# A change to a kernel

A Trainium2 kernel in Tile. Each change is traced through the code before it is run; then its result is given, and at the end why.

## The reference

~~~python
import numpy as np
import jax
import jax.numpy as jnp
def _softmax(x, axis=-1):
    return jax.nn.softmax(x, axis=axis)
def _gelu(x):
    return jax.nn.gelu(x, approximate=True)
def _silu(x):
    return jax.nn.silu(x)
def _sigmoid(x):
    return jax.nn.sigmoid(x)
def _layernorm(x, axis=-1, eps=1e-05):
    m = jnp.mean(x, axis=axis, keepdims=True)
    v = jnp.var(x, axis=axis, keepdims=True)
    return (x - m) / jnp.sqrt(v + eps)
def _scatter_add(tgt, idx, src, axis=0):
    return tgt.at[idx].add(src)
def _segment_sum(src, seg, n):
    return jax.ops.segment_sum(src, seg, n)
kernel_name = 'mk_gnn_preln_d1_gnn_r8_42dbf4'
def setup_inputs(seed: int=0):
    np.random.seed(seed)
    _w = jnp.asarray
    def _rec_inputs():
        import jax
        import jax.numpy as jnp
        _gk = jax.random.key(seed)
        x = -0.0003713 + 1 * jax.random.normal(jax.random.fold_in(_gk, 1), (12500, 128), jnp.float32)
        src = jax.random.randint(jax.random.fold_in(_gk, 2), (200000,), 0, 12500, jnp.int32)
        dst = jax.random.randint(jax.random.fold_in(_gk, 3), (200000,), 0, 12500, jnp.int32)
        _o = jnp.argsort(dst, stable=True)
        src = src[_o]
        dst = dst[_o]
        edge_weight = jax.random.uniform(jax.random.fold_in(_gk, 12), (200000,), jnp.float32, 0.0, 0.999999)
        return (x, src, dst, edge_weight)
    x, src, dst, edge_weight = _rec_inputs()
    def _L0_gnn_setup():
        import jax
        import jax.numpy as jnp
        import numpy as np
        N = 12500
        D = 128
        M = 200000
        TOPK = 16
        DECAY_LAMBDA = 1.0
        key = jax.random.key(seed)
        ks = jax.random.split(key, 7)
        scale = 1.0 / np.sqrt(D)
        return {'node_feats': jax.random.normal(ks[0], (N, D), jnp.float32), 'edge_index': jax.random.randint(ks[1], (2, M), 0, N, dtype=jnp.int64), 'edge_dt': jax.random.uniform(ks[2], (M,), jnp.float32), 'W_self': jax.random.normal(ks[3], (D, D), jnp.float32) * scale, 'W_msg': jax.random.normal(ks[4], (D, D), jnp.float32) * scale, 'W_Q': jax.random.normal(ks[5], (D, D), jnp.float32) * scale, 'W_K': jax.random.normal(ks[6], (D, D), jnp.float32) * scale}
    _L0_gnn_all = _L0_gnn_setup()
    _L0_gnn_in = {k: v for k, v in _L0_gnn_all.items() if k in ('W_self', 'W_msg', 'W_Q', 'W_K')}
    del _L0_gnn_all
    return {'x': x, 'src': src, 'dst': dst, 'edge_weight': edge_weight, 'L0_gnn_W_self': _L0_gnn_in['W_self'], 'L0_gnn_W_msg': _L0_gnn_in['W_msg'], 'L0_gnn_W_Q': _L0_gnn_in['W_Q'], 'L0_gnn_W_K': _L0_gnn_in['W_K']}
def reference(x, src, dst, edge_weight, L0_gnn_W_self, L0_gnn_W_msg, L0_gnn_W_Q, L0_gnn_W_K):
    import jax
    import jax.numpy as jnp
    def _L0_gnn_ref(node_feats, edge_index, edge_dt, W_self, W_msg, W_Q, W_K):
        import jax
        import jax.numpy as jnp
        import numpy as np
        N = 12500
        D = 128
        M = 200000
        TOPK = 16
        DECAY_LAMBDA = 1.0
        n, d = node_feats.shape
        src, dst = (edge_index[0], edge_index[1])
        Qv = node_feats @ W_Q.T
        Ku = node_feats @ W_K.T
        score = jnp.einsum('md,md->m', Qv[dst], Ku[src]) * (1.0 / np.sqrt(d))
        score = score * jnp.exp(-DECAY_LAMBDA * edge_dt)
        order = jnp.lexsort((-score, dst))
        dst_s = dst[order]
        src_s = src[order]
        score_s = score[order]
        seg_start = jnp.searchsorted(dst_s, dst_s, side='left')
        rank = jnp.arange(dst_s.shape[0]) - seg_start
        keep = rank < TOPK
        neg_inf = jnp.float32(-jnp.inf)
        score_m = jnp.where(keep, score_s, neg_inf)
        seg_max = jax.ops.segment_max(score_m, dst_s, num_segments=n, indices_are_sorted=True)
        w = jnp.where(keep, jnp.exp(score_m - seg_max[dst_s]), 0.0)
        denom = jax.ops.segment_sum(w, dst_s, num_segments=n, indices_are_sorted=True)
        alpha = w / jnp.where(denom[dst_s] > 0, denom[dst_s], 1.0)
        msgs = node_feats[src_s] @ W_msg.T
        agg = jax.ops.segment_sum(alpha[:, None] * msgs, dst_s, num_segments=n, indices_are_sorted=True)
        return jax.nn.relu(node_feats @ W_self.T + agg)
    edge_index = jnp.stack([src, dst])
    h = jnp.maximum(_layernorm(x, axis=-1), 0.0)
    x = x + _L0_gnn_ref(h, edge_index, edge_weight, L0_gnn_W_self, L0_gnn_W_msg, L0_gnn_W_Q, L0_gnn_W_K)
    return x
_drawn_inputs = setup_inputs
def setup_inputs(seed=0):
    import zlib
    import numpy as np
    out = dict(_drawn_inputs(seed))
    spreads = {}
    factors = {}
    for name, (base, spread) in spreads.items():
        noise = np.random.default_rng([zlib.crc32(name.encode()), seed]).standard_normal(out[name].shape)
        drawn = base * np.exp(spread * noise) if base else spread * noise
        out[name] = jnp.asarray(drawn.astype(out[name].dtype))
    for name, factor in factors.items():
        out[name] = (out[name] * factor).astype(out[name].dtype)
    return out
~~~

## The kernel

This version passes the check below. Parts that the changes do not touch are left out, as marked.

~~~python
import math
from contextlib import ExitStack
import concourse.bass as bass
import concourse.tile as tile
from concourse import mybir
from concourse.bass import ds
from concourse.masks import make_identity
from concourse._compat import with_exitstack
F32 = mybir.dt.float32
BF16 = mybir.dt.bfloat16
I32 = mybir.dt.int32
U32 = mybir.dt.uint32
U8 = mybir.dt.uint8
AF = mybir.ActivationFunctionType
OP = mybir.AluOpType
AX = mybir.AxisListType
SP = mybir.EngineType.SP
ACT = mybir.EngineType.Activation
PSUM = bass.MemoryType.PSUM
P = 128
TOPK = 16
# ... lines 22 to 24 left out
GC = 12
NQ = 4
QC = GC // NQ
QN = P // NQ
SQ = 32
HALO = 64
QE = QC * P
HW = QE + HALO
WB = -(-HW // P)
CPR = 14
GPR = 2
MID = QN // 2 - 1
BIG = 2.0 ** 110
CUT = -(2.0 ** 75)
LOW = -(2.0 ** 126)
# ... lines 40 to 52 stand in the diff
BT = BN // P
REACH = 64
MQ = REACH + QN // 2
MA = 2 * REACH + QN
def largest_divisor(n, most):
    return max(d for d in range(1, most + 1) if n % d == 0)
def bc(ap, n):
    return ap.unsqueeze(2).to_broadcast([ap.shape[0], ap.shape[1], n])
# ... lines 61 to 63 left out
def gnn_layer(
# ... lines 65 to 67 left out
    src: bass.AP,
# ... lines 69 to 75 left out
):
    nc = tc.nc
    N, D = x.shape
    (M,) = src.shape
    assert D == P and N >= BN and M < 1 << 24
    NT = -(-N // P)
    LAST = N - (NT - 1) * P
    CH = -(-M // P)
    G = -(-CH // GC)
    U = NQ * G
    NL = N * QE // M
    assert NL * M == N * QE
    NB = -(-N // BN)
    assert (CH - GC * (G - 1)) % QC == 0
    UV = -(-M // QE)
    RW = CPR * P
    RR = -(-CH // CPR)
    RF = M // RW
    REM = M - RF * RW
    assert RR <= P and RF > 1 and (REM == 0 or REM >= P)
    CW = max(GC * (G + 1), RR * CPR)
    DW = GPR * GC * P
    DR = -(-G // GPR)
    DL = HALO + DW + P
    DF = M // DW
    DK = DF if M > DF * DW else DF - 1
    NW = GPR * NQ
    assert DR <= P and DK > 1 and DK * DW + P <= M and DK == DR - 1
    RG, FG = 4, 2
    assert DR * GPR % RG == 0
    const = ctx.enter_context(tc.tile_pool(name="const", bufs=1))
    dram = ctx.enter_context(tc.tile_pool(name="dram", bufs=1, space=bass.MemoryType.DRAM))
    psum = ctx.enter_context(tc.tile_pool(name="psum", bufs=1, space=PSUM))
    h_tab = dram.tile([N, D], F32, name="h_tab")
# ... lines 110 to 115 stand in the diff
    ones = const.tile([P, 1], F32, name="ones")
    nvec = const.tile([P, 1], F32, name="nvec")
    nmod = const.tile([P, 1], F32, name="nmod")
    apart = const.tile([2 * NQ + 1, P], BF16, name="apart")
    rels = [const.tile([2 * NQ + 1, RG * HW], BF16, name=f"rels{i}") for i in range(2)]
    qh = [const.tile([P, NQ * QN], F32, name=f"qh{i}") for i in range(QB)]
    wt = [const.tile([P, WB * P], F32, name=f"wt{i}") for i in range(2)]
    wT = [const.tile([P, WB * P], F32, name=f"wT{i}") for i in range(2)]
    acc = [psum.tile([P, 2, P], F32, name=f"acc{k}") for k in range(2)]
    a_qk = const.tile([P, P], F32, name="a_qk")
    wselfT = const.tile([P, P], F32, name="wselfT")
    wmsgT = const.tile([P, P], F32, name="wmsgT")
    idx_all = const.tile([P, CW], I32, name="idx_all")
    row_i = const.tile([1, U], I32, name="row_i")
    any_i = const.tile([1, 1], I32, name="any_i")
# ... lines 131 to 142 stand in the diff
            T[g]["hs"] = rows_pool.tile([P, GC, D], F32, name="hs", bufs=HB)
        for j in range(j0, j1):
            d = nc.gpsimd.indirect_dma_start(
                out=T[g]["hs"][:, j, :], out_offset=None, in_=table[0:N, :],
                in_offset=bass.IndirectOffsetOnAxis(ap=index(j), axis=0))
        return d
    AT_ONCE = 32
    SYNC = mybir.DependencyInfo(mybir.DependencyClass.Sync, mybir.DependencyReason.DATA)
    pe = {}
    def gathers_begun(gs, table, after=None):
        for g in gs:
            d = gather(g, 0, 1, lambda j: idx_all[:, GC * g + j:GC * g + j + 1], table)
            if after is not None:
                tc.add_manual_dep(d.ins, after.ins.name, SYNC, reason="behind a step of x's norms")
            gather(g, 1, own[g], lambda j: idx_all[:, GC * g + j:GC * g + j + 1], table)
    def mm(*args, **how):
        pe["last"] = nc.tensor.matmul(*args, **how)
# ... lines 160 to 166 stand in the diff
            if t == 3:
                between()
            nc.vector.bn_stats(st[:, t, :], rows[:, t, :])
        (m0, v0), (m1, v1) = ((st[:, :, k], st[:, :, k + 1]) for k in (1, 4))
        sm = pool.tile([rows.shape[0], n], F32, bufs=1, name=f"sm{name}")
        dm = pool.tile([rows.shape[0], n], F32, bufs=1, name=f"dm{name}")
        rs = pool.tile([rows.shape[0], n], F32, bufs=1, name=f"rs{name}")
        nc.vector.tensor_sub(dm, m0, m1)
        nc.vector.tensor_add(sm, m0, m1)
        nc.vector.scalar_tensor_tensor(dm, dm, D / 4.0, dm, op0=OP.mult, op1=OP.mult)
        nc.vector.tensor_add(rs, v0, v1)
        nc.vector.tensor_add(rs, rs, dm)
        nc.vector.tensor_scalar(rs, rs, 1.0 / D, EPS, op0=OP.mult, op1=OP.add)
# ... lines 180 to 182 left out
    def normed(rows, n0, n1, rs, sm):
        if n0 == 0:
            nc.vector.reciprocal(rs, rs)
            nc.vector.scalar_tensor_tensor(sm, sm, -0.5, rs, op0=OP.mult, op1=OP.mult)
        for t in range(n0, n1):
            norms.append(nc.scalar.activation(rows[:, t, :], rows[:, t, :], AF.Relu, bias=sm[:, t:t + 1],
                                              scale=rs[:, t:t + 1]))
    def raw_stats(g):
        T[g]["raw"] = row_stats(rows_pool, T[g]["hs"], own[g], f"r{g % 2}")
    def raw_normed(g):
        normed(T[g]["hs"], 0, own[g], *T[g]["raw"])
    B = [{} for _ in range(NB)]
    tiles_of = lambda b: -(-(min(N, BN * (b + 1)) - BN * b) // P)
    def block_loaded(into, table, b):
        n = min(N, BN * (b + 1)) - BN * b
        full = n // P
        if full:
            nc.sync.dma_start(into[:, 0:full, :],
                              table[BN * b:BN * b + P * full, :].rearrange("(t p) d -> p t d", p=P))
        if n > P * full:
            nc.sync.dma_start(into[0:n - P * full, full, :], table[BN * b + P * full:BN * b + n, :])
    def load_h(b, table=h_tab):
        B[b]["hb"] = hb = rows_pool.tile([P, BT, D], F32, name="hb", bufs=2)
        if BN * (b + 1) > N:
            nc.vector.memset(hb, 0.0)
        block_loaded(hb, table, b)
# ... lines 209 to 211 left out
    HP = largest_divisor(N, P)
    HT = N // HP
    sizes, left = [], HT
    for n in (5, 10, 20, 25, 25, 15):
        sizes.append(min(n, left))
        left -= sizes[-1]
    sizes = [n for n in sizes + [left] if n]
    cuts = [(a, b) for a, b in ((0, HP - HP % 16), (HP - HP % 16, HP)) if a < b]
    by_part = lambda a: a[0:N, :].rearrange("(p t) d -> p t d", t=HT)
    with tc.tile_pool(name="edges", bufs=1) as ep, ExitStack() as stage:
# ... lines 222 to 228 stand in the diff
        row = ep.tile([1, 2, U + 1], F32, name="row")
        line = ep.tile([1, UV], F32, name="line")
        ws = [ep.tile([P, P], F32, name=f"w{k}_sb") for k in range(4)]
        def sixteens(a, b):
            m = b - (b - a) % 16
            return [(p, q) for p, q in ((a, m), (m, b)) if p < q]
        def load_rows(t, a):
            for p0, p1 in sixteens(0, RF):
                nc.sync.dma_start(t[p0:p1, 0:RW], a[p0 * RW:p1 * RW].rearrange("(p c) -> p c", c=RW))
            if REM:
                nc.sync.dma_start(t[RF:RF + 1, 0:REM], a[RF * RW:M].rearrange("(p c) -> p c", p=1))
                nc.sync.dma_start(t[RF:RF + 1, REM:RW], a[0:RW - REM].rearrange("(p c) -> p c", p=1))
        def to_columns(rows, lo, put):
            for j0 in range(0, CPR, 4):
                j1 = min(j0 + 4, CPR)
                pt = bank("t", 2)
                for j in range(j0, j1):
                    nc.tensor.transpose(pt[:, (j - j0) * RR:(j - j0 + 1) * RR],
                                        rows[:, lo + j * P:lo + (j + 1) * P], ident[0:RR, 0:RR])
                put(lambda t: t[:, j0:j1, :],
                    pt[:, 0:(j1 - j0) * RR].rearrange("e (j p) -> e j p", p=RR))
        first_i = ep.tile([P, AHEAD], I32, name="first_i")
        nc.sync.dma_start(first_i, src[0:AHEAD * P].rearrange("(c p) -> p c", p=P))
        load_rows(src_r, src)
        nc.sync.dma_start(b_i[:, 1:UV], bass.AP(dst.tensor, dst.offset + QE - 1, [[QE, 1], [QE, UV - 1]]))
        make_identity(nc, ident)
# ... lines 255 to 257 left out
        nc.gpsimd.memset(dst_r[0:1, 0:HALO], -1)
        nc.gpsimd.iota(line, pattern=[[NL, UV]], base=0, channel_multiplier=0,
                       allow_small_or_imprecise_dtypes=True)
        def load_dst():
            nc.sync.dma_start(dst_r[0:1, HALO:DL], dst[0:DW + P].rearrange("(p c) -> p c", p=1))
            for p0, p1 in sixteens(1, DK):
                nc.sync.dma_start(dst_r[p0:p1, :],
                                  bass.AP(dst.tensor, dst.offset + p0 * DW - HALO, [[DW, p1 - p0], [1, DL]]))
            nc.sync.dma_start(dst_r[DK:DK + 1, 0:HALO + M - DK * DW],
                              dst[DK * DW - HALO:M].rearrange("(p c) -> p c", p=1))
        xs, t = [], 0
        for i, n in enumerate(sizes):
            xg = prep.tile([HP, n, D], F32, name=f"xg{i}")
# ... lines 271 to 289 left out
        src_f = src_r.bitcast(F32)[:, 0:RW]
# ... lines 291 to 306 left out
        first, count = row[:, 0, 0:U], row[:, 1, 0:U]
# ... lines 308 to 312 left out
        def lanes_made():
# ... lines 314 to 325 left out
            of_part = form[:, 0:2 * NQ].rearrange("p (k c) -> p k c", c=2)
            nc.vector.tensor_scalar(of_part[:, :, 0], lane, mid, 2.0 * BIG, op0=OP.mult, op1=OP.mult)
            nc.vector.tensor_scalar(of_part[:, :, 1], lane, -BIG, None, op0=OP.mult)
            nc.vector.scalar_tensor_tensor(form[:, 2 * NQ:2 * NQ + 1], mid, -BIG, mid, op0=OP.mult, op1=OP.mult)
        def firsts_made():
            nc.vector.tensor_scalar(row[:, 0, 1:UV], b_i[:, 1:UV], 1.0, None, op0=OP.add)
            nc.vector.tensor_sub(count, row[:, 0, 1:U + 1], first)
            nc.vector.tensor_copy(row_i, first)
            nc.vector.tensor_sub(line, row[:, 0, 0:UV], line)
        def nears_begun():
            gathers_begun((5,), x, nc.scalar.copy(dst_f, dst_r))
            for w in range(NW):
                c = HALO + QE * w
                nc.vector.tensor_scalar(near[:, w, :], dst_f[:, c:c + HW], dst_f[:, c - 1:c], float(MID + 1),
                                        op0=OP.subtract, op1=OP.subtract)
        def nears_made():
            nc.vector.tensor_scalar(near, near, -float(MID + 1), float(MID + 1), op0=OP.max, op1=OP.min)
        ahead = {1: lanes_made, 2: firsts_made}
        def between(i):
            if i in ahead:
                ahead[i]()
            finish(i)
        for i in range(len(xs)):
            if i + 1 < len(xs):
                stat[i + 1] = row_stats(prep, xs[i + 1][2], sizes[i + 1], f"x{i + 1}", lambda: between(i))
# ... lines 351 to 356 left out
        gathers_begun((RAW,), h_tab)
# ... lines 358 to 360 left out
        nc.tensor.transpose(pw[:, P:2 * P], ws[2], ident)
        nc.tensor.transpose(pw[:, 2 * P:3 * P], ws[3], ident)
        raw_normed(0)
        nc.scalar.mul(a_qk, pw[:, 0:P], 1.0 / math.sqrt(D))
        nc.scalar.copy(wselfT, pw[:, P:2 * P])
        nc.scalar.copy(wmsgT, pw[:, 2 * P:3 * P])
        pb = bank("s", 2)
        nc.tensor.transpose(pb[0:2 * NQ + 1, 0:P], form, ident)
        nc.scalar.copy(apart, pb[0:2 * NQ + 1, 0:P])
        normed(B[0]["hb"], 0, BT, *block0)
        raw_normed(1)
        fade = nc.scalar.activation(ew_r[:, 0:RW], ew_r[:, 0:RW], AF.Exp, scale=-1.0)
# ... lines 373 to 378 stand in the diff
        fell = ep.tile([DR, DW // FP], F32, name="fell")
        drops = ep.tile([DR, DW], BF16, name="drops")
        for k in range(DW // FP):
            c = HALO + FP * k
            before = bank("s", 2)[0:DR, :]
            nc.scalar.copy(before, dst_f[:, c - 1:c - 1 + FP])
            nc.vector.scalar_tensor_tensor(drops[:, FP * k:FP * (k + 1)], before, 0.0, dst_f[:, c:c + FP],
                                           op0=OP.add, op1=OP.is_gt, accum_out=fell[:, k:k + 1])
        spill = ep.tile([DR, NW], F32, name="spill")
        ends_at = lambda c: dst_f[:, c:c + DW - QE + 1:QE]
        c = HALO + QE
        nc.vector.tensor_tensor(spill, ends_at(c - 1), ends_at(c + HALO), op=OP.is_equal)
        nc.vector.tensor_reduce(bad[0:DR, 2:3], spill, axis=AX.X, op=OP.add)
        nc.vector.tensor_reduce(bad[0:DR, 1:2], fell, axis=AX.X, op=OP.add)
        ends = ep.tile([RR, 2], F32, name="ends")
        nc.vector.tensor_reduce(ends[:, 0:1], ew_r[:, 0:RW], axis=AX.X, op=OP.min)
        nc.vector.tensor_reduce(ends[:, 1:2], ew_r[:, 0:RW], axis=AX.X, op=OP.max)
        nc.vector.tensor_scalar(ends[:, 0:1], ends[:, 0:1], LEAST, None, op0=OP.is_lt)
        nc.vector.tensor_scalar(ends[:, 1:2], ends[:, 1:2], MOST, None, op0=OP.is_gt)
        nc.vector.tensor_add(bad[0:RR, 0:1], ends[:, 0:1], ends[:, 1:2])
        flags = ep.tile([1, 4], F32, name="flags")
        nc.vector.tensor_reduce(flags[:, 0:1], count, axis=AX.X, op=OP.max)
        nc.vector.tensor_scalar(flags[:, 0:1], flags[:, 0:1], float(QN - 1), None, op0=OP.is_gt)
        nc.vector.tensor_tensor(line, line, line, op=OP.mult)
        nc.vector.tensor_reduce(flags[:, 1:2], line, axis=AX.X, op=OP.max)
        nc.vector.tensor_scalar(flags[:, 1:2], flags[:, 1:2], (REACH + 0.5) ** 2, None, op0=OP.is_gt)
        nc.vector.tensor_reduce(bad[0:1, 3:4], flags[:, 0:2], axis=AX.X, op=OP.add)
        badc = rows_pool.tile([P, 4], F32, name="badc")
        nc.vector.tensor_copy(badc, bad)
    def all_checked():
# ... lines 409 to 411 left out
        nc.vector.tensor_reduce(total, pb[0:1, 0:4], axis=AX.X, op=OP.add)
# ... lines 413 to 415 left out
    def to_out(pool, po, hT_cols, agg, rden, x_t):
        agn = pool.tile([P, D], F32, name="agn")
        nc.scalar.activation(agn, agg, AF.Copy, scale=rden)
        nc.tensor.transpose(po[:, 0:P], agn, ident)
        aggT = pool.tile([P, P], F32, name="aggT")
        nc.scalar.copy(aggT, po[:, 0:P])
        nc.tensor.matmul(po[:, P:2 * P], lhsT=hT_cols, rhs=wselfT, start=True, stop=False)
        nc.tensor.matmul(po[:, P:2 * P], lhsT=aggT, rhs=wmsgT, start=False, stop=True)
        o = pool.tile([P, D], F32, name="o")
        nc.vector.scalar_tensor_tensor(o, po[:, P:2 * P], 0.0, x_t, op0=OP.max, op1=OP.add)
        return o
    def softmax_rest(pool, v16):
        top = pool.tile([P, 1], F32, name="top")
        nc.vector.tensor_scalar(top, v16[:, 0:1], FLOOR, None, op0=OP.max)
        nm = pool.tile([P, 1], F32, name="nm")
# ... lines 431 to 433 left out
        nc.scalar.activation(e16, v16, AF.Exp, bias=nm, accum_out=den)
# ... lines 435 to 438 left out
    with tc.tile_pool(name="win", bufs=2) as win:
        starts = {}
        table = win.tile([P, NB * BN], F32, name="table", bufs=1)
        def behind(d, product):
            if product is not None:
                tc.add_manual_dep(d.ins, product.ins.name, SYNC, reason="behind the last of some products")
        def starts_known(g):
            n = min(SG, G - g)
            valid = min(NQ * n, UV - NQ * g)
            _, found = nc.values_load_multi_w_load_instructions(
                row_i[0:1, NQ * g:NQ * g + valid], engines=[ACT], min_val=0, max_val=N,
                skip_runtime_bounds_check_because="nodes' numbers")
            for k, st in enumerate(found):
                starts[NQ * g + k] = st
        def at_window(u, base, cols):
            st = nc.s_assert_within(starts[u] - base, 0, cols - QN, skip_runtime_bounds_check_because="told by line")
# ... lines 455 to 460 left out
        def h_out(b, by=None):
# ... lines 462 to 464 left out
        def q_made(b):
            n = tiles_of(b) * P
            B[b]["pq"] = po = bank("o", 2)
            mm(po[:, 0:n], lhsT=a_qk, rhs=B[b]["hT"][:, 0:n], start=True, stop=True)
        def q_window(b):
            if "q" not in B[b]:
                B[b]["q"] = win.tile([P, MQ + BN + MQ], F32, name="qw", bufs=4)
            return B[b]["q"]
        def q_out(b):
            n = tiles_of(b) * P
            po = B[b]["pq"]
            nc.scalar.copy(q_window(b)[:, MQ:MQ + n], po[:, 0:n])
            if b:
                nc.scalar.copy(q_window(b - 1)[:, MQ + BN:], po[:, 0:MQ])
            if b + 1 < NB:
                nc.scalar.copy(q_window(b + 1)[:, 0:MQ], po[:, BN - MQ:BN])
        def placed(g):
            if g % SG == 0:
                starts_known(g)
            for h in range(windows(g)):
                u = NQ * g + h
                b = (NL * u + QN // 2) // BN
                d = nc.scalar.copy(qh[g % QB][:, QN * h:QN * (h + 1)],
                                   B[b]["q"][:, at_window(u, BN * b - MQ, MQ + BN + MQ)])
                if h == 0 and g >= QB:
                    behind(d, T[g - QB]["scored"])
            T[g]["placed"] = d
        def load_faded(g0):
            into = win.tile([P, FG, HW], F32, name="faded")
            n = min(FG, G - g0)
            for g in range(g0, g0 + n):
                T[g]["faded"] = into[:, g - g0, :]
            whole = [k for k in range(n) if windows(g0 + k) == NQ]
            for k in [k for k in range(n) if k not in whole]:
                g = g0 + k
                nc.sync.dma_start(into[0:QN * windows(g), k, :],
                                  bass.AP(d_tab.tensor, d_tab.offset + GC * P * g, [[QE, windows(g)], [0, QN], [1, HW]]))
                nc.sync.dma_start(into[QN * windows(g):, k, :],
                                  bass.AP(d_tab.tensor, d_tab.offset + GC * P * g, [[0, P - QN * windows(g)], [1, HW]]))
            for h in range(NQ if whole else 0):
                nc.sync.dma_start(into[QN * h:QN * (h + 1), 0:len(whole), :],
                                  bass.AP(d_tab.tensor, d_tab.offset + GC * P * g0 + QE * h,
                                          [[0, QN], [GC * P, len(whole)], [1, HW]]))
        def load_rels(g):
            if g % RG == 0:
                d = nc.sync.dma_start(rels[g // RG % 2][0:2 * NQ, :].rearrange("k (g c) -> k g c", g=RG),
                                  m_rows[g:g + RG, :].rearrange("g (k c) -> k g c", k=2 * NQ))
                if g >= 2 * RG:
                    behind(d, T[g - RG - 1]["scored"])
# ... lines 514 to 569 stand in the diff
            ps = T[g]["ps"]
            for h in hs:
                if h == 0:
                    mm(ps[:, 0:HW], lhsT=apart, rhs=rels[g // RG % 2][:, HW * (g % RG):HW * (g % RG + 1)],
# ... lines 574 to 584 stand in the diff
            first_out(g)
            exps(g)
            second(g)
# ... lines 588 to 599 stand in the diff
            nc.vector.match_replace(rest, T[g]["v16"][:, 0:8], T[g]["s"], LOW)
        def second(g):
            nc.vector.max(T[g]["v16"][:, 8:16], T[g]["rest"])
        def second_out(g):
# ... lines 604 to 612 stand in the diff
                                           op0=OP.is_equal, op1=OP.mult, accum_out=den)
        def one_over_sum(g):
            T[g]["rden"] = rden = win.tile([P, 1], F32, name="rden", bufs=8)
            nc.vector.tensor_scalar(rden, T[g]["den"], 0.25, None, op0=OP.max)
            nc.vector.reciprocal(rden, rden)
        def weights_turned(g):
            T[g]["pw"] = pw = bank("t", 2)
            for k in range(WB):
                turn(pw[:, k * P:(k + 1) * P], wt[g % 2][:, k * P:(k + 1) * P], ident)
        def weights_out(g):
            of = lambda t, order: t.rearrange(f"p ({order} n) -> p k q n", n=QN, k=WB)
            nc.scalar.copy(of(wT[g % 2], "q k"), of(T[g]["pw"], "k q"))
        def sums(g):
            pa, n = acc[g % 2][:, 0, :], windows(g)
            full = [QC + (QC * (h + 1) < own[g] or g + 1 < G) for h in range(n)]
            shared = [h for h in range(0, n - 1, 2) if full[h] > QC]
            begun = [h in shared or h - 1 in shared for h in range(n)]
            parts = [(h, QC) for h in shared]
            parts += [(h, k) for k in range(QC + 1) for h in range(n)
                      if k < full[h] and not (h in shared and k == QC) and not (h - 1 in shared and k == 0)]
# ... lines 633 to 640 stand in the diff
                   start=wide == 2 or not begun[h], stop=True, skip_group_check=True)
                begun[h] = True
            T[g]["summed"] = pe["last"]
            if HB <= g + HB < G:
                gather_next(g + HB)
        def means(g):
            means_begun(g)
            means_turned(g)
        def means_begun(g):
            n = QN * windows(g)
            T[g]["mean"] = mean = win.tile([P, D], F32, name="mean")
            d = nc.scalar.activation(mean[0:n, :], acc[g % 2][0:n, 0, :], AF.Copy, scale=T[g]["rden"][0:n, :])
            behind(d, T[g]["summed"])
        def means_turned(g):
# ... lines 655 to 662 stand in the diff
                        if "sum" not in B[b]:
                            B[b]["sum"] = win.tile([P, MA + BN + MA], F32, name="sum", bufs=3)
                            if b == NB - 1:
                                nc.vector.memset(B[b]["sum"], 0.0)
                        d = nc.scalar.copy(B[b]["sum"][:, at_window(u, BN * b - MA, MA + BN + MA)],
                                       acc[g % 2][:, 1, QN * h:QN * (h + 1)])
        def load_x(b):
            B[b]["x"] = xb = win.tile([P, BT, D], F32, name="xb")
            if BN * (b + 1) > N:
                nc.vector.memset(xb, 0.0)
            block_loaded(xb, x, b)
        def products(b):
            B[b]["po"] = po = bank("o", 2)
            for t in range(tiles_of(b)):
                c = slice(t * P, (t + 1) * P)
                mm(po[:, c], lhsT=B[b]["hT"][:, c], rhs=wselfT, start=True, stop=False)
                mm(po[:, c], lhsT=B[b]["sum"][:, MA + t * P:MA + (t + 1) * P], rhs=wmsgT, start=False, stop=True)
        def output(b):
            n = tiles_of(b)
            B[b]["o"] = o = win.tile([P, BT, D], F32, name="o")
            nc.vector.scalar_tensor_tensor(o[:, 0:n, :], B[b]["po"][:, 0:n * P].rearrange("p (t d) -> p t d", d=D), 0.0,
                                           B[b]["x"][:, 0:n, :], op0=OP.max, op1=OP.add)
        def store(b):
            o = B[b]["stored"] = B[b]["o"]
            n = min(N, BN * (b + 1)) - BN * b
# ... lines 688 to 692 left out
        def at(g, stage, *args):
            if 0 <= g < G:
                stage(g, *args)
        need_q = [-(-(BN * b - REACH - QN + 1 - NL * (NQ - 1)) // (NL * NQ)) for b in range(NB)]
        full_at = [min(G, -(-(BN * (b + 1) + REACH) // (NL * NQ))) - 1 for b in range(NB)]
# ... lines 698 to 701 left out
        load_rels(0)
        h_turned(0)
        h_out(0)
        q_made(0)
        q_out(0)
        in_pass = lambda i: range(2 * i + 3, min(2 * i + 5, NB)) if i >= -1 else range(0)
# ... lines 708 to 767 stand in the diff
            for b in in_pass(i + 1):
                if "hb" not in B[b]:
                    load_h(b)
            blocks(q_made, [None] + need_q[1:], i + 5)
            for b in range(NB):
                if "po" in B[b] and "o" not in B[b] and B[b]["made"] < i:
                    output(b)
                if "po" not in B[b] and full_at[b] < len(done["out"]):
                    load_x(b)
                    products(b)
                    B[b]["made"] = i
            if 0 <= i + 3 - 2 and i + 3 < RAW and i + 3 >= 2:
# ... lines 780 to 786 left out
                if full_at[b] <= g:
                    for key, stage in (("x", load_x), ("po", products), ("o", output), ("stored", store)):
                        if key not in B[b]:
                            stage(b)
        while len(done["means"]) <= END:
            some_means(END, len(done["means"]))
# ... lines 793 to 799 stand in the diff
            at(g, load_rels)
            for b in range(NB):
                if full_at[b] <= p and "x" not in B[b]:
                    load_x(b)
            early = g < G - 2
            if r > END:
                weights_turned(r)
# ... lines 807 to 811 left out
            if g == G - 1:
                placed(g)
                edges_by_turns(g, 1, 3, by=nc.scalar.copy)
            scores(p, *range(NQ))
            if g == G - 1:
                scores(g, *range(NQ))
# ... lines 818 to 821 left out
            if r - 1 > END:
                sums_out(r - 1)
# ... lines 824 to 826 left out
            if g < G - 1:
                edges_by_turns(g, 1, 3, by=nc.scalar.copy)
# ... lines 829 to 831 left out
            edges_by_turns(g, 4, by=nc.scalar.copy)
            if g < G - 1:
# ... lines 834 to 836 left out
                edges_by_turns(g, 8, by=nc.vector.tensor_copy)
        p, g = G - 2, G - 1
        means(r)
        sums_out(r)
        searched(g)
        weights_turned(p)
# ... lines 843 to 855 left out
    GR = 4
    GP = largest_divisor(M // GR, P)
    GE = GR * GP
    NCHUNK = M // GE
    NB = NT + 1
    assert NCHUNK * GE == M and NB <= P
    with tc.tile_pool(name="gen", bufs=1) as gen, tc.If(nc.values_load(
            any_i[0:1, 0:1], min_val=0, max_val=1,
            skip_runtime_bounds_check_because="0 or 1") > 0):
# ... lines 865 to 896 left out
        nc.vector.tensor_scalar(spread, uns, float(NCHUNK), 1.0, op0=OP.mult, op1=OP.add)
# ... lines 898 to 902 left out
        nc.vector.tensor_scalar(chi, chi, float(NCHUNK), None, op0=OP.min)
        nc.vector.tensor_copy(rows_i[:, 1, :], clo)
        nc.vector.tensor_copy(rows_i[:, 2, :], chi)
        def named_rows(put, numbers, n):
            for e in range(0, n, AT_ONCE):
                f = min(e + AT_ONCE, n)
                _, found = nc.values_load_multi_w_load_instructions(
                    numbers[0:1, e:f], engines=[SP], min_val=0, max_val=N - 1,
                    skip_runtime_bounds_check_because="nodes' numbers")
# ... lines 912 to 919 left out
        def chunk(k):
            k = nc.s_assert_within(k, 0, NCHUNK - 1,
                                   skip_runtime_bounds_check_because="the loop ends at NCHUNK or before")
# ... lines 923 to 932 left out
            hs = gen.tile([GP, GR, D], F32, name="ghs")
            nc.sync.dma_start(hs, h_edges[ds(k * GE, GE), :].rearrange("(c p) d -> p c d", p=GP))
            pt = bank("t", 2)
# ... lines 936 to 938 left out
            hdT = gen.tile([P, GE], F32, name="ghdT")
            nc.scalar.copy(hdT, pt[:, 0:GE])
            ps = bank("o", 2)
# ... lines 942 to 946 left out
            at = gen.tile([P, TOPK], U32, name="gat")
# ... lines 948 to 961 left out
        def known(field, T, most, engines=None):
            more = {} if engines is None else {"engines": engines}
            return nc.values_load(rows_i[0:1, field, ds(T, 1)], min_val=0, max_val=most,
                                  skip_runtime_bounds_check_because="clamped above", **more)
        with tc.For_i(0, NT, 1) as T:
# ... lines 967 to 982 left out
            _, e16, rden = softmax_rest(gen, cand[:, 0:TOPK])
# ... lines 984 to 999 left out
def kernel(**inputs):
# ... lines 1001 to 1007 left out
    for name in _INS:
        a = _np.ascontiguousarray(inputs[name])
        arrays[f"in_{name}_dram"] = a
        args.append(nc.dram_tensor(f"in_{name}_dram", a.shape, _mybir.dt.from_np(a.dtype), kind="ExternalInput").ap())
    shape = arrays["in_x_dram"].shape
    args.append(nc.dram_tensor("out_0_dram", shape, F32, kind="ExternalOutput").ap())
# ... lines 1014 to 1017 left out
~~~

## The check

Each version is built for the chip and then run in the instruction-level simulator with its race detector on. The run must end, and the outputs must be finite and agree with the reference within bounds. A version can fail by a data race, a semaphore race, a deadlock, NaN or inf, wrong values, a read of memory that it has not written, or a refusal by the build. The simulator fills memory that was never written with NaN and refuses most reads of bytes that still belong to an earlier tile. Tile gives a tile its slot at its first write; tiles of one tag take their slots in the order in which the code first writes them, while other ready work may be reordered; a deadlock over slots is found when the kernel is built. The race detector takes semaphore waits and drains, with what follows from them, as order. Queue order serves between TensorE's matmuls and transposes, except in the row-tile case below; on another engine it does not order a compute instruction's write after an earlier compute instruction's read, whatever the distance. It also counts as data races, when nothing orders them, two engines on one PSUM bank and 32-partition quadrant, reads included; two matmuls from different row tiles of one tiling mode into one bank and quadrant; and two Pool instructions in which different Q7 cores both read or both write the same 16 partitions, the cores being counted from each operand's start partition. A wait on an engine's compute instruction covers its earlier compute instructions. Most reads of SBUF or PSUM bytes last written under another tensor's name are refused, padding included.

## Change 1, to the kernel above

~~~diff
--- before.py
+++ after.py
@@ -40,13 +40,13 @@
 LEAST, MOST = 2.0 ** -30, 4.0
 RAW = 6
 XRUN = 5
-HB = 10
+HB = 9
 QB = 4
 LATE = 11
 FIRST_OFF, FIRST_COLS = 15, 11
-MOST_KNOWN = 28
-EVERY, TAKEN = 4, 3
-ACT_COLS, DVE_COLS = 56, 40
+ACT_COLS = (0, 0, 0, 0, 0)
+DVE_COLS = (0, 0, 0, 0, 0, 0, 0)
+TABLE_AT = 105440
 SG = 2
 AHEAD = 6
 BN = 512
@@ -110,6 +110,7 @@
     m_rows = dram.tile([DR * GPR, NQ * 2 * HW], BF16, name="m_rows")
     h_edges = dram.tile([M, D], F32, name="h_edges")
     d_tab = dram.tile([RR * RW], F32, name="d_tab")
+    a_tab = dram.tile([RR * RW], I32, name="a_tab")
     def bank(tag, bufs):
         return psum.tile([P, 512], F32, tag=tag, bufs=bufs, name=tag)
     ident = const.tile([P, P], F32, name="ident")
@@ -131,12 +132,15 @@
     uns = const.tile([1, 1], F32, name="uns")
     rows_pool = ctx.enter_context(tc.tile_pool(name="rows", bufs=1))
     own = [min(GC, CH - GC * g) for g in range(G)]
-    OFF = GC - 1
-    by_column = [g for g in range(FIRST_OFF, G - LATE) if (g - FIRST_OFF) % EVERY < TAKEN and own[g] == GC]
-    in_turn = [(g, k) for g in by_column for k in range(P)]
-    per_pass = ACT_COLS + DVE_COLS
-    for n, g in enumerate(by_column):
-        assert FIRST_COLS + (P * (n + 1) - 1) // per_pass <= g - 3
+    per_pass = sum(ACT_COLS) + sum(DVE_COLS)
+    off = [0] * G
+    for n, g in enumerate(range(FIRST_OFF, G - LATE)):
+        off[g] = (n + 1) * per_pass // P - n * per_pass // P
+        assert own[g] == GC and off[g] < QC
+    in_turn = [(g, k) for g in range(G) for k in range(P * off[g])]
+    begins = {g: FIRST_COLS + n // per_pass for n, (g, k) in enumerate(in_turn) if k == 0}
+    for n, (g, k) in enumerate(in_turn):
+        assert FIRST_COLS + n // per_pass <= g - 3
     T = [{} for _ in range(G)]
     def gather(g, j0, j1, index, table=h_tab):
         if j0 == 0:
@@ -160,7 +164,7 @@
     def turn(*args):
         pe["last"] = nc.tensor.transpose(*args)
     def gather_next(g):
-        gather(g, 0, OFF if g in by_column else own[g], lambda j: idx_all[:, GC * g + j:GC * g + j + 1])
+        gather(g, 0, own[g] - off[g], lambda j: idx_all[:, GC * g + j:GC * g + j + 1])
     def row_stats(pool, rows, n, name, between=lambda: None):
         st = pool.tile([rows.shape[0], n, 6], F32, bufs=1, name=f"st{name}")
         for t in range(n):
@@ -222,7 +226,7 @@
         prep = stage.enter_context(tc.tile_pool(name="prep", bufs=1))
         src_r = ep.tile([RR, RW], I32, name="src_r")
         dst_r = ep.tile([DR, DL], I32, name="dst_r")
-        ew_r = src_r.bitcast(F32)
+        ew_r = ep.tile([RR, RW], F32, name="ew_r")
         m_r = ep.tile([DR, NW, 2, HW], BF16, name="m_r")
         b_i = ep.tile([1, U], I32, name="b_i")
         bad = ep.tile([P, 4], F32, name="bad")
@@ -373,6 +377,9 @@
         for p0, p1 in sixteens(0, RR):
             nc.sync.dma_start(d_tab[p0 * RW:p1 * RW].rearrange("(p c) -> p c", c=RW), ew_r[p0:p1, 0:RW])
         gathers_begun((RAW + 1,), h_tab, fade)
+        nc.vector.tensor_scalar(src_r, src_f, 4.0, float(TABLE_AT), op0=OP.mult, op1=OP.add)
+        for p0, p1 in sixteens(0, RR):
+            nc.sync.dma_start(a_tab[p0 * RW:p1 * RW].rearrange("(p c) -> p c", c=RW), src_r[p0:p1, :])
         nc.scalar.activation(m_r[:, :, 1, :], near, AF.Square)
         nc.sync.dma_start(m_rows.rearrange("(r g) c -> r (g c)", g=GPR), m_r.rearrange("r w k c -> r (w k c)"))
         FP = 512
@@ -514,56 +521,76 @@
             if g % FG == 0:
                 load_faded(g)
         def numbers_loaded(g):
-            T[g]["numbers"] = t = win.tile([1, P], I32, name="numbers", bufs=3)
-            e = (GC * g + OFF) * P
-            nc.sync.dma_start(t, src[e:e + P].rearrange("(o p) -> o p", o=1))
-        def columns(g, a, b, engine, copy):
-            if "cols" not in T[g]:
-                T[g]["cols"] = win.tile([P, P], F32, name="cols", bufs=3)
-            for c in range(a, b, MOST_KNOWN):
-                _, found = nc.values_load_multi_w_load_instructions(
-                    T[g]["numbers"][0:1, c:min(b, c + MOST_KNOWN)], engines=[engine], min_val=0, max_val=N - 1,
-                    skip_runtime_bounds_check_because="nodes' numbers")
-                for k, st in enumerate(found):
-                    copy(T[g]["cols"][:, c + k:c + k + 1], table[:, ds(st, 1)])
-        def some_columns(i, a, b, engine, copy):
-            n = (i - FIRST_COLS) * per_pass
-            mine = in_turn[n + a:n + b] if n >= 0 else []
-            for g in sorted({g for g, k in mine}):
-                ks = [k for h, k in mine if h == g]
-                columns(g, ks[0], ks[-1] + 1, engine, copy)
-        def begins(g):
-            return FIRST_COLS + P * by_column.index(g) // per_pass
+            T[g]["numbers"] = t = win.tile([1, P * off[g]], I32, name="numbers", bufs=3)
+            T[g]["cols"] = win.tile([P, P * off[g]], F32, name="cols", bufs=5)
+            e = (GC * (g + 1) - off[g]) * P
+            nc.sync.dma_start(t, a_tab[e:e + P * off[g]].rearrange("(o p) -> o p", o=1))
+        def at_byte(st):
+            return nc.s_assert_within(st - TABLE_AT, 0, 4 * (N - 1),
+                                      skip_runtime_bounds_check_because="four times a node's number")
+        class Stream:
+            def __init__(self, engine, copy, first, ns):
+                self.engine, self.copy, self.first, self.ns = engine, copy, first, ns
+                self.known = []
+            def begin(self, i):
+                n = (i - FIRST_COLS) * per_pass + self.first
+                self.left = in_turn[n:n + sum(self.ns)] if n >= 0 else []
+            def know(self, slot):
+                mine, self.left = self.left[:self.ns[slot]], self.left[self.ns[slot]:]
+                for g in sorted({g for g, k in mine}):
+                    ks = [k for h, k in mine if h == g]
+                    _, found = nc.values_load_multi_w_load_instructions(
+                        T[g]["numbers"][0:1, ks[0]:ks[-1] + 1], engines=[self.engine], min_val=TABLE_AT,
+                        max_val=TABLE_AT + 4 * (N - 1), skip_runtime_bounds_check_because="made of nodes' numbers")
+                    self.known += [(g, k, st) for k, st in zip(ks, found)]
+            def take(self, n=None):
+                mine = self.known[:n]
+                self.known = self.known[len(mine):]
+                for g, k, st in mine:
+                    self.copy(T[g]["cols"].bitcast(U8)[:, 4 * k:4 * k + 4], table.bitcast(U8)[:, ds(at_byte(st), 4)])
+            def both(self, slot):
+                self.know(slot)
+                self.take()
+        on_act = Stream(ACT, nc.scalar.copy, 0, ACT_COLS)
+        on_dve = Stream(mybir.EngineType.DVE, nc.vector.tensor_copy, sum(ACT_COLS), DVE_COLS)
         def turned_begun(g):
             if "hdT" not in T[g]:
-                T[g]["hdT"] = win.tile([P, GC * P + HALO], F32, name="hdT", bufs=3)
+                T[g]["hdT"] = win.tile([P, GC * P], F32, name="hdT", bufs=3)
                 if g == G - 1:
+                    assert own[g] < GC
                     nc.vector.memset(T[g]["hdT"][:, own[g] * P:own[g] * P + HALO], 0.0)
-        def edges_by_turns(g, c, m=4, by=None, over=False):
-            n = min(m, own[g] - c)
-            columned = g in by_column and c + n > OFF
-            if columned:
-                n = OFF - c
+        def edges_by_turns(g, c, m=4, by=None):
+            gathered = own[g] - off[g]
+            n = min(m, gathered - c)
+            columned = off[g] and c + m >= own[g]
             if n > 0:
                 turned_begun(g)
                 pt = bank("t", 2)
                 for j in range(n):
                     turn(pt[:, j * P:(j + 1) * P], T[g]["hs"][:, c + j, :], ident)
                 if columned:
-                    turn(pt[:, n * P:(n + 1) * P], T[g]["cols"], ident)
-                if over:
-                    T[g - 1]["over"] = nc.scalar.copy(T[g - 1]["hdT"][:, GC * P:], pt[:, 0:HALO])
+                    for j in range(off[g]):
+                        turn(pt[:, (n + j) * P:(n + j + 1) * P], T[g]["cols"][:, j * P:(j + 1) * P], ident)
                 out = by or (nc.vector.tensor_copy if c == 0 else nc.scalar.copy)
                 T[g]["turned"] = out(T[g]["hdT"][:, c * P:(c + n) * P], pt[:, 0:n * P])
+                if c == 0:
+                    T[g]["first"] = T[g]["turned"]
                 if columned:
-                    T[g]["rows"] = win.tile([P, D], F32, name="rows", bufs=4)
-                    nc.vector.tensor_copy(T[g]["rows"], pt[:, n * P:(n + 1) * P])
-                    T[g]["turned"] = nc.vector.tensor_copy(T[g]["hdT"][:, OFF * P:GC * P], T[g]["cols"])
+                    T[g]["rows"] = win.tile([P, P * off[g]], F32, name="rows", bufs=4)
+                    nc.vector.tensor_copy(T[g]["rows"], pt[:, n * P:(n + off[g]) * P])
                 if g == 1 and c + n == GC:
                     gathers_begun((RAW + 2,), h_tab, T[g]["turned"])
-        def edges_over(g):
-            if g:
-                T[g - 1]["over"] = nc.scalar.copy(T[g - 1]["hdT"][:, GC * P:], T[g]["hdT"][:, 0:HALO])
+        def pieces(g, h):
+            a, b = QE * h, QE * (h + 1)
+            cut = P * (own[g] - off[g])
+            if b < P * own[g] or g == G - 1:
+                out = [(0, T[g]["hdT"][:, a:b + HALO])]
+            elif off[g]:
+                out = [(0, T[g]["hdT"][:, a:cut])] if a < cut else []
+                out += [(cut - a, T[g]["cols"]), (QE, T[g + 1]["hdT"][:, 0:HALO])]
+            else:
+                out = [(0, T[g]["hdT"][:, a:b]), (QE, T[g + 1]["hdT"][:, 0:HALO])]
+            return out
         def scores(g, *hs):
             if 0 in hs:
                 T[g]["ps"] = bank("s", 2)
@@ -574,11 +601,12 @@
                        start=True, stop=True)
                     for what in ("placed", "turned"):
                         behind(pe["last"], T[g].get(what))
-                    if NQ - 1 in hs:
-                        behind(pe["last"], T[g].get("over"))
+                    if NQ - 1 in hs and g + 1 < G:
+                        behind(pe["last"], T[g + 1].get("first"))
                 if h < windows(g):
-                    mm(ps[QN * h:QN * (h + 1), 0:HW], lhsT=qh[g % QB][:, QN * h:QN * (h + 1)],
-                       rhs=T[g]["hdT"][:, QE * h:QE * h + HW], start=False, stop=True, skip_group_check=True)
+                    for c, these in pieces(g, h):
+                        mm(ps[QN * h:QN * (h + 1), c:c + these.shape[1]], lhsT=qh[g % QB][:, QN * h:QN * (h + 1)],
+                           rhs=these, start=False, stop=True, skip_group_check=True)
                     T[g]["scored"] = pe["last"]
         def searched(g):
             best_begun(g)
@@ -588,12 +616,16 @@
             second_out(g)
             weights(g)
             one_over_sum(g)
-        def best_begun(g):
+        def best_begun(g, stream=None):
             T[g]["s"] = s = win.tile([P, HW], F32, name="s", bufs=1)
             T[g]["v16"] = v16 = win.tile([P, TOPK], F32, name="v16")
             T[g]["nm"] = nm = win.tile([P, 1], F32, name="nm")
             nc.vector.tensor_tensor(s, T[g]["ps"][:, 0:HW], T[g]["faded"], op=OP.mult)
+            if stream:
+                stream.both(0)
             nc.vector.max(v16[:, 0:8], s)
+            if stream:
+                stream.both(1)
             nc.vector.tensor_scalar(nm, v16[:, 0:1], CUT, -1.0, op0=OP.max, op1=OP.mult)
         def first_out(g):
             T[g]["rest"] = rest = win.tile([P, HW], F32, name="rest", bufs=1)
@@ -604,9 +636,7 @@
             nc.vector.match_replace(T[g]["rest"], T[g]["v16"][:, 8:16], T[g]["rest"], LOW)
         def exps(g):
             ps = T[g]["ps"][:, 0:HW]
-            d = nc.scalar.activation(ps, T[g]["s"], AF.Exp, bias=T[g]["nm"])
-            if g == 0:
-                gathers_begun((RAW + 3,), h_tab, d)
+            nc.scalar.activation(ps, T[g]["s"], AF.Exp, bias=T[g]["nm"])
         def weights(g):
             T[g]["den"] = den = win.tile([P, 1], F32, name="den")
             nc.vector.scalar_tensor_tensor(wt[g % 2][:, 0:HW], T[g]["rest"], LOW, T[g]["ps"][:, 0:HW],
@@ -633,8 +663,9 @@
             for i, (h, k) in enumerate(parts):
                 j = QC * h + k
                 rows = T[g]["hs"][:, j, :] if j < own[g] else T[g + 1]["hs"][:, 0, :]
-                if j == OFF and g in by_column:
-                    rows = T[g]["rows"]
+                if own[g] - off[g] <= j < own[g]:
+                    at = D * (j - (own[g] - off[g]))
+                    rows = T[g]["rows"][:, at:at + D]
                 wide = 2 if i < len(shared) else 1
                 c = WB * QN * h + QN * k
                 mm(pa[QN * h:QN * (h + wide), :], lhsT=wT[g % 2][:, c:c + QN * wide], rhs=rows,
@@ -655,8 +686,9 @@
             n = QN * windows(g)
             turn(acc[g % 2][:, 1, 0:n], T[g]["mean"][0:n, :], ident[0:n, 0:n])
             T[g]["mean_turned"] = pe["last"]
-        def sums_out(g):
+        def sums_out(g, between=lambda: None):
             for h in range(windows(g)):
+                between()
                 u = NQ * g + h
                 for b in range(NB):
                     if BN * b - REACH - QN < NL * u < BN * (b + 1) + REACH:
@@ -708,60 +740,67 @@
         for b in in_pass(-1):
             load_h(b)
         END = G - LATE - 1
-        DVE = mybir.EngineType.DVE
         done = {"means": [], "out": []}
         def some_means(i, g):
             while len(done["out"]) < g - 1:
                 some_out(i, len(done["out"]))
             means(g)
             done["means"].append(i)
-        def some_out(i, g):
-            sums_out(g)
+        def some_out(i, g, between=lambda: None):
+            sums_out(g, between)
             done["out"].append(i)
         for i in range(-2, END + 1):
             more = i < END
             if i + 2 >= FG:
                 at(i + 2, load_rels)
-            for g in by_column:
-                if begins(g) == i + 2:
+            for g, n in begins.items():
+                if n == i + 1:
                     numbers_loaded(g)
+            on_act.begin(i)
+            on_dve.begin(i)
             for b in range(NB):
                 if "o" in B[b] and "stored" not in B[b]:
                     store(b)
             if i >= 0:
-                best_begun(i)
+                best_begun(i, on_dve)
                 first_out(i)
+                on_dve.both(2)
                 exps(i)
+            on_act.both(0)
             if i >= 1:
                 sums(i - 1)
                 means_begun(i - 1)
+            on_act.both(1)
             blocks(q_out, [None] + need_q[1:], i + 3)
             if more:
                 edges_by_turns(i + 2, 0, by=nc.scalar.copy)
+            on_act.both(2)
             if i >= 1:
                 means_turned(i - 1)
                 done["means"].append(i)
             if more:
-                edges_over(i + 2)
                 at(i + 1, placed)
                 edges_by_turns(i + 2, 4, by=nc.scalar.copy)
-            some_columns(i, 0, ACT_COLS // 2, ACT, nc.scalar.copy)
-            if i >= 0:
-                second(i)
-                second_out(i)
-                weights(i)
-                one_over_sum(i)
-                weights_turned(i)
+            on_act.both(3)
             if more and i + 1 >= 0:
                 scores(i + 1, *range(NQ))
             if i >= 0:
+                second(i)
+                on_dve.both(3)
+                second_out(i)
+                on_dve.both(4)
+                weights(i)
+                on_dve.both(5)
+                one_over_sum(i)
+                weights_turned(i)
                 weights_out(i)
-            some_columns(i, ACT_COLS, per_pass, DVE, nc.vector.tensor_copy)
+            on_act.know(4)
+            if i >= 1:
+                some_out(i, i - 1, lambda: on_act.take(ACT_COLS[4] // NQ))
+            on_act.take()
             if more:
                 edges_by_turns(i + 2, 8, by=nc.vector.tensor_copy)
-            if i >= 1:
-                some_out(i, i - 1)
-            some_columns(i, ACT_COLS // 2, ACT_COLS, ACT, nc.scalar.copy)
+            on_dve.both(6)
             for b in in_pass(i):
                 h_turned(b)
                 h_out(b, nc.vector.tensor_copy)
@@ -793,7 +832,7 @@
         while len(done["out"]) <= END:
             some_out(END, len(done["out"]))
         def begun(g):
-            edges_by_turns(g, 0, 1, over=True)
+            edges_by_turns(g, 0, 1)
         begun(END + 2)
         for g in range(END + 2, G):
             p, i, r = g - 1, g - 2, g - 2
~~~

### Trace

1. Hunks, in order.
 - Constants: `HB` 10→9 (tag "hs"). `ACT_COLS` and `DVE_COLS` become tuples of zeros. `TABLE_AT` is added, and `MOST_KNOWN`, `EVERY`, `TAKEN` are removed.
 - DRAM: a new tile `a_tab` [RR*RW] I32.
 - `by_column` is replaced by `off`, `in_turn`, `begins`; `gather_next` uses `own[g] - off[g]`.
 - `ew_r` becomes its own tile instead of a bitcast of `src_r`. A `tensor_scalar` writes `src_r`, and a DMA stores it to `a_tab`.
 - The column code becomes `class Stream`. `hdT` shrinks to GC*P columns, `over` goes, and `pieces` makes the last window read `T[g + 1]["hdT"]`.
 - `scores` waits for `first` of g+1 instead of `over`, and issues one or two matmuls per window.
 - `best_begun` and `sums_out` take hooks; the start of gather RAW+3 is removed; `sums` indexes `rows` by `off`.
 - Main loop: `scores(i + 1)` moves ahead of `second(i)`, and `some_out` moves ahead of `edges_by_turns(i + 2, 8)`. `begun` drops `over=True`.

2. Sizes. CH = ceil(200000/128) = 1563, G = 131, and own = 12 except own[130] = 3. QC = 3, QE = 384, HW = 448. RW = 1792, RF = 111, REM = 1088, RR = 112. END = 131-11-1 = 119.

3. Do zero column counts break the build's Python? `per_pass` = 0, so `off[g] = (n + 1) * per_pass // P - n * per_pass // P` is 0 for every g, and 0 < 3 with own[g] = 12 holds for g = 15..119. `in_turn` is empty, so `n // per_pass` in `begins` and in the assert is never evaluated, and nothing divides by zero. `begins.items()` is empty, so `numbers_loaded` never runs.

4. `Stream` at run time: `begin(i)` for i = -2 gives n = (-13)*0 + 0 = 0, left = in_turn[0:0] = []. `know` slices empty lists; `take(ACT_COLS[4] // NQ)` takes `known[:0]`; `take()` takes `known[:None]`, also empty. Every pass calls `begin` on both streams before any `both`. No register load and no copy is emitted, so `at_byte`, the U8 views and the value 105440 as an address are never used. `table` loses the streams' copies as readers here, which is harmless.

5. Are all the edges' rows still gathered? With off = 0, `gather_next` gathers all 12 columns (3 for g = 130). In `sums`, `own[g] - off[g] <= j < own[g]` is 12 <= j < 12, never true, so rows come from `hs`, or from column 0 of g+1's `hs`. The local name `at` in `sums` is never assigned on this path, and no printed line of `sums` calls the outer `at`. Closed.

6. Slots of "hs" with HB = 9. RAW = 6: the early gathers reach 5 in `nears_begun`, 6 by `gathers_begun((RAW,), h_tab)`, 7 behind `fade`, and 8 in `edges_by_turns(1, 8)` where c + n = 12. The removed start was g = 9. Does anybody now gather 9? `if HB <= g + HB < G: gather_next(g + HB)` with g = 0 gives 9 <= 9, so `sums(0)` starts it; g = 121 gives 130, and 122 stops. Group 9 takes the slot of 0, whose readers (its turns and `sums(0)` among them) stand before it in the code. In general hs[g] is read last by `sums(g)`, after `sums(g - 1)` read its column 0. No slot cycle. The first turn of group 9 is at pass 7; its gather is written in pass 1. Good.

7. `ew_r` as its own tile: who writes it before `fade`? The printed reader is `nc.scalar.activation(ew_r[:, 0:RW], ew_r[:, 0:RW], AF.Exp, scale=-1.0)`. The load of the weights is in the lines left out. `load_rows` fills rows 0..110 and then row 111 in two pieces (1088 and 704 columns), so all of 112 x 1792 is covered if it is called with `ew_r`. A load under that name now reaches the new tile; nothing printed shows otherwise.

8. `nc.vector.tensor_scalar(src_r, src_f, 4.0, float(TABLE_AT), ...)` is in place: fp32 in and int32 out at identical addresses. The Trainium skill's Vector page warns about shifted overlap in the two-port mode, with wrong elements in dst[K/2-sh, K/2); the shift here is 0, so that range is empty. `src_r` is a whole loaded tile. The earlier readers of `src_f` are transposes on TensorE, and Tile puts the write after them. Could a wrong number here matter? `a_tab` is read only by `numbers_loaded`, which never runs. The store covers partitions 0..111 x 1792, matching RR*RW. The DMA's read of `src_r` holds the tile until it lands. Closed.

9. Space. The edges phase gains 7168 B for `ew_r` and loses one `hs` slot, 12*128*4 = 6144 B: net +1024 B per partition. The whole total cannot be formed, since tiles in left-out lines belong to it. In the win phase three `hdT` tiles lose 256 B each, and `numbers`, `cols`, `rows` are never allocated, so that phase shrinks. The growth is small; it remains a slight residual risk.

10. `pieces`. For g < 130: h = 0 reads hdT[0:448], h = 2 reads hdT[768:1216], and h = 3 has b = 1536, not < 1536, with off 0, giving (0, hdT[1152:1536]) and (384, T[g+1] hdT[0:64]). Output columns are 0..383 and 384..447: 448 in all, disjoint. For g = 130, one window: hdT[0:448]; columns 0..383 are turned and 384..447 zeroed by the memset, with own 3 < 12.

11. Accumulation: does splitting the last window damage it? The `apart` matmul has start=True over all 128 partitions and 448 columns, setting the bits. Both pieces use start=False on the same 32-partition output slice with K = 128, so each adds once per column. The Trainium skill's PSUM page says a matmul without `first_mm` adds where the bit is set. Both pieces come from the same row tile, and TensorE writes land in issue order. Closed.

12. Is hdT[g+1][0:64] written before it is read? Pass -1: `edges_by_turns(1, 0)` then `scores(0)`. Pass 50: turns 52, scores 51. Pass 118: turns 120, scores 119. Tail: `begun(121)` before the loop, then at g = 121 `scores(120)` reads hdT[121]. The later calls of `begun` are in left-out lines; the old `over` copy, needed by the same `scores(p)`, came from the same calls. At g = 130, `scores(129)` reads columns 0..63 of hdT[130]. `T[g + 1].get("first")` is the copy with c == 0, made once per group.

13. hdT slots: three. At pass i, hdT[i+2] takes the slot of hdT[i-1], read last by `scores(i - 1)` in pass i-2. The new reader of hdT[i+2] is `scores(i + 1)` in the same pass, after the writes at c = 0 and 4; the write at c = 8 touches columns 1024..1535, disjoint from 0..63. In the tail hdT[g+1] takes hdT[g-2], scored one iteration earlier. No cycle, no overwrite.

14. Moving `scores(i + 1)` before `second(i)`: it needs a bank of tag "s". There are two: ps[i] is still used by `weights(i)`, and ps[i+1] takes ps[i-1]'s, released by `weights(i - 1)` in the preceding pass. Its inputs `placed(i + 1)`, rels and hdT all stand earlier. Tag "t" keeps the order (i+2,0), (i+2,4), `weights_turned(i)`, (i+2,8). Two ps tiles are in different banks, so DVE reading ps[i] while PE fills ps[i+1] is no collision.

15. Moving `some_out(i, i - 1)` earlier: it reads acc[(i-1)%2][:, 1] after `means_turned(i - 1)`, written earlier in the pass; `sums(i + 1)` overwrites that acc two passes later. `placed(i + 1)` and the ACT-held `starts` precede it. `done["out"]` is still updated before `products` is decided.

16. Weighing: no fault found. The riskiest new access is PE's read of `T[g + 1]["hdT"][:, 0:HALO]`, closed by `behind(pe["last"], T[g + 1].get("first"))` and by the turn of i+2 standing before `scores(i + 1)`. Residual risk lies in the 1024 B of edges space and the left-out load of `ew_r`. The forecast is a pass; the zero counts only switch the columns off, and every edge is still gathered and scored.

Verdict before the run: it passes the check (chance of passing: 88 in 100).

### Result

The version passed the check. It also gave the right result on a Trainium2 chip.

## Why change 1 passed

A near version gave wrong values:

~~~text
output 0 (12500, 128): relative error 9.048e-02 (under 2e-2 is asked for); farthest at (2844, 48): 3.0142717361450195 for 1.3884942531585693
~~~

From that version to this one:

~~~diff
--- before.py
+++ after.py
@@ -45,6 +45,6 @@
 LATE = 11
 FIRST_OFF, FIRST_COLS = 15, 11
-ACT_COLS = (10, 6, 10, 12, 22)
-DVE_COLS = (9, 10, 10, 10, 10, 10, 9)
+ACT_COLS = (0, 0, 0, 0, 0)
+DVE_COLS = (0, 0, 0, 0, 0, 0, 0)
 TABLE_AT = 105440
 SG = 2
@@ -665,6 +665,6 @@
                 rows = T[g]["hs"][:, j, :] if j < own[g] else T[g + 1]["hs"][:, 0, :]
                 if own[g] - off[g] <= j < own[g]:
-                    k = j - (own[g] - off[g])
-                    rows = T[g]["rows"][:, D * k:D * (k + 1)]
+                    at = D * (j - (own[g] - off[g]))
+                    rows = T[g]["rows"][:, at:at + D]
                 wide = 2 if i < len(shared) else 1
                 c = WB * QN * h + QN * k
~~~

With `ACT_COLS` and `DVE_COLS` all zero, `per_pass` is 0, every `off[g]` is 0, and `own[g] - off[g] <= j < own[g]` is never true. Every row then comes from `hs`, and the two streams emit no register-addressed copy. The new name `at` leaves the loop variable of `for i, (h, k) in enumerate(parts)` alone, so `c = WB * QN * h + QN * k` picks the weights of the same edge column.

The near version had counts of 60 and 68, so `per_pass` is 128 and `off[g]` is 1 for groups 15 to 119. At j = 11, h = 3 and k = 2, its line `k = j - (own[g] - off[g])` set k to 0. Then c became 128*3 = 384 in place of 448: the rows of column 11 were multiplied by the weights of k = 0. The values stay finite but are wrong, as the message says. Its farthest node, 2844, lies near group 29 (NL*NQ = 96 nodes a group), inside that range.

The rule, that an assignment in the body rebinds the loop variable, comes from the code. Either hunk alone would remove this fault; neither was run alone. The zero counts also switch off the rest of the column path, so no run separates the overwritten k from another fault there, though the overwritten k is certain from the code. The value of `TABLE_AT` cancels: `a_tab` adds it and `at_byte` subtracts it.

The trace in hindsight. The forecast was right. Steps 3, 4 and 5 decided it: zero counts empty `in_turn`, both streams issue nothing, and `sums` reads only `hs`. Step 5 also checked the local name `at`. Steps 10 to 13 closed another live change, the last window's read of the next group's `hdT`.

The trace did not ask what a nonzero `off` would do to k and c, which this version does not need.

Step 7 rested on the left-out load of `ew_r`, step 8 on left-out readers of `src_f`, step 12 on left-out calls of `begun`, and step 9 on a total that could not be formed. The pass settles all four for this version. The streams' register-addressed column path is not run by this version; the only run of it shown is the near version's, which failed.

To carry over. When a loop body computes a temporary index, check that its name is not a loop variable that a later line of the same trip still uses, as k is in `c = WB * QN * h + QN * k`; and when counts are set to zero, work out which branches still run.
